# A change to a kernel

A Trainium2 kernel in Tile for eight cores. Each change is traced through the code before it is run; then its result is given, and at the end why.

## The inputs

From the reference program:

~~~python
kernel_name = 'mk_adj_resnorm_d4_adj_256_d4dc5c'
~~~

The reference program's inputs, by name, type and shape, before any split over the cores:

~~~text
x: bfloat16 [4096, 256]
adj: bfloat16 [4096, 4096]
L0_gnn_Wqkv: bfloat16 [256, 768]
L0_gnn_bqkv: bfloat16 [768]
L0_gnn_Wout: bfloat16 [256, 256]
L0_gnn_bout: bfloat16 [256]
L0_gnn_graph_bias: bfloat16 [1, 1, 1]
L1_gnn_W: bfloat16 [256, 256]
L1_gnn_a: bfloat16 [512]
L2_gnn_W: bfloat16 [256, 256]
L2_gnn_b: bfloat16 [256]
L3_gnn_W: bfloat16 [256, 256]
~~~

## The kernel

This version passes the check below.

~~~python
from concourse import bass, mybir, masks
BF = mybir.dt.bfloat16
F32 = mybir.dt.float32
I32 = mybir.dt.int32
ALU = mybir.AluOpType
ACTF = mybir.ActivationFunctionType
AX = mybir.AxisListType
EPS = 1e-5
D_LO, D_HI = 1e-25, 1e30
AB_HI = 30.0
T = 4
R = 8
KV = 516
GROUP = [list(range(R))]
def input_shard_spec():
    return {"adj": (("core_a", "core_b", "hbm"), None)}
def kernel(tc, ins, outs):
    nc = tc.nc
    pid = nc.sync.partition_id()
    pidv = nc.vector.partition_id()
    out = outs[0]
    with tc.sbuf_pool(name="keep", bufs=1) as keep, tc.sbuf_pool(name="work", bufs=2) as work:
        ET = mybir.EngineType
        early = tc.manual_schedule(engines={ET.PE, ET.Activation, ET.DVE, ET.Pool, ET.SP})
        early.__enter__()
        nc.scalar.preload_act_table_set("natural_log_exp_and_others")
        xo = keep.tile([128, T, 256], BF, name="xo")
        nc.sync.dma_start(out=xo[:], in_=ins["x"][bass.ds(pid * 512, 512), :].rearrange("(t p) d -> p t d", p=128))
        wqkv = keep.tile([128, 2, 768], BF, name="wqkv")
        bqk = keep.tile([128, 4], BF, name="bqk")
        bvr = keep.tile([1, 256], BF, name="bvr")
        gb = keep.tile([128, 1], BF, name="gb")
        ident = keep.tile([128, 128], BF, name="ident")
        qblk = keep.tile([128, 2, T, 2, 128], BF, name="qblk")
        a12 = keep.tile([128, 2, 2], BF, name="a12")
        a12s = keep.tile([128, 4], BF, name="a12s")
        bias0 = keep.tile([128, 256], BF, name="bias0")
        bias2 = keep.tile([128, 256], BF, name="bias2")
        wout = keep.tile([128, 2, 256], BF, name="wout")
        w1 = keep.tile([128, 2, 260], BF, name="w1")
        w2n = keep.tile([128, 2, 256], BF, name="w2n")
        w3 = keep.tile([128, 2, 256], BF, name="w3")
        eps = keep.tile([128, 1], F32, name="eps")
        nc.vector.memset(eps[:], EPS)
        onesc = keep.tile([128, 1], BF, name="onesc")
        nc.vector.memset(onesc[:], 1.0)
        onesr = keep.tile([1, 128], BF, name="onesr")
        nc.vector.memset(onesr[:], 1.0)
        bqkf = keep.tile([128, 4], F32, name="bqkf")
        gbf = keep.tile([128, 1], F32, name="gbf")
        adjT = [keep.tile([128, R, 512], BF, name=f"adjT{t}") for t in range(T)]
        kvs_all = keep.tile([128, T, KV], BF, name="kvs")
        kvs = [kvs_all[:, t, :] for t in range(T)]
        kva = [keep.tile([128, R, KV], BF, name=f"kva{t}") for t in range(T)]
        s1 = [keep.tile([128, 259], BF, name=f"s1_{t}") for t in range(T)]
        e1 = [keep.tile([128, R, 260], BF, name=f"e1_{t}") for t in range(T)]
        s2 = [keep.tile([128, 258], BF, name=f"s2_{t}") for t in range(T)]
        s3 = [keep.tile([128, 256], BF, name=f"s3_{t}") for t in range(T)]
        s4 = [keep.tile([128, 256], BF, name=f"s4_{t}") for t in range(T)]
        cb = keep.tile([128, 512], F32, name="cb")
        eb = keep.tile([128, 512], BF, name="eb")
        xb = keep.tile([128, T, 256], F32, name="xb")
        xn = keep.tile([128, T, 256], BF, name="xn")
        x2p = keep.tile([128, T, 256], F32, name="x2p")
        deg = keep.tile([128, T], F32, name="deg")
        dinv = keep.tile([128, T], F32, name="dinv")
        dinv2 = keep.tile([128, T], F32, name="dinv2")
        av = keep.tile([128, T], F32, name="av")
        w2T = keep.tile([128, 2, 256], BF, name="w2T")
        wa1r = keep.tile([128, 2, 2, 128], BF, name="wa1r")
        bad = keep.tile([128, T], F32, name="bad")
        flag = keep.tile([1, 1], I32, name="flag")
        shared = [a[:] for g in (kva, e1) for a in g]
        adjq = ins["adj"].rearrange("(q p) c -> q p c", p=128)
        outv = out[:, :].rearrange("(r t p) f -> t p r f", r=R, p=128)
        def gather(dst, src, cc, k):
            dst = dst[:, :, 0:src.shape[-1]]
            inc = cc.remote_dma_broadcast_einops(dst, src[:], remote_sem=cc.sems[k], repeat="R p f -> S p R f")
            cc.wait_inc(cc.sems[k], inc, acquire=[dst])
        def rsqrt(o, i, bias):
            nc.scalar.activation(o, i, ACTF.Ln, bias=bias)
            nc.scalar.activation(o, o, ACTF.Exp, scale=-0.5)
        def ln_tiles():
            return work.tile([128, 6], F32, name="st"), work.tile([128, 2], F32, name="mv"), work.tile([128, 1], F32, name="rs")
        def layernorm(src_ap, dst):
            st, mv, rs = ln_tiles()
            nc.vector.bn_stats(out=st[:], in_=src_ap)
            nc.vector.bn_aggr(out=mv[:], in_=st[:])
            rsqrt(rs[:], mv[:, 1:2], eps[:])
            nc.vector.tensor_scalar(out=dst, in0=src_ap, scalar1=mv[:, 0:1], scalar2=rs[:], op0=ALU.subtract, op1=ALU.mult)
        def transposed_stages(psum, src_bf):
            tp = psum.tile([128, 2, 128], BF, name="xtp", tag="ep", bufs=1)
            for k in range(2):
                nc.tensor.transpose(tp[:, k, :], src_bf[:, k * 128:(k + 1) * 128], ident[:])
            yield
            xt = work.tile([128, 2, 128], BF, name="xt")
            nc.scalar.copy(xt[:], tp[:])
            return xt
        def transposed(psum, src_bf, tag="ep"):
            tp = psum.tile([128, 2, 128], BF, name="xtp", tag=tag, bufs=2 if tag == "tp" else 1)
            for k in range(2):
                nc.tensor.transpose(tp[:, k, :], src_bf[:, k * 128:(k + 1) * 128], ident[:])
            xt = work.tile([128, 2, 128], BF, name="xt")
            nc.scalar.copy(xt[:], tp[:])
            return xt
        def accumulators(psa):
            return [psa.tile([128, 512], F32, name="accs", tag=f"accs{q}", bufs=1) for q in range(T)]
        def l0_head(acc, t, slow):
            a4 = acc[:, 0:260].rearrange("p (h c) -> p h c", h=4)
            den = work.tile([128, 4], F32, name="den")
            rc = work.tile([128, 4], F32, name="rc")
            nc.vector.reciprocal(rc[:], a4[:, :, 64])
            nc.vector.tensor_copy(den[:], a4[:, :, 64])
            if not slow:
                nc.vector.tensor_copy(deg[:, t:t + 1], acc[:, 260:261])
            o = work.tile([128, 4, 64], BF, name="o")
            nc.vector.tensor_tensor(out=o[:], in0=a4[:, :, 0:64], in1=rc[:].unsqueeze(2).to_broadcast([128, 4, 64]), op=ALU.mult)
            return den, o
        def l0_epilogue(ps, den, o, t, slow, cc):
            ot = yield from transposed_stages(ps, o[:].rearrange("p h c -> p (h c)"))
            yield
            py = ps.tile([128, 256], F32, name="py", tag="ep", bufs=1)
            for k in range(2):
                nc.tensor.matmul(py[:], lhsT=ot[:, k, :], rhs=wout[:, k, :], start=(k == 0), stop=(k == 1))
            yield
            y = work.tile([128, 256], F32, name="y")
            nc.vector.tensor_tensor(out=y[:], in0=py[:], in1=xb[:, t, :], op=ALU.add)
            yield
            st, mv, rs = ln_tiles()
            nc.vector.bn_stats(out=st[:], in_=y[:])
            nc.vector.bn_aggr(out=mv[:], in_=st[:])
            yield
            yield
            nc.scalar.activation(rs[:], mv[:, 1:2], ACTF.Ln, bias=eps[:])
            yield
            nc.scalar.activation(rs[:], rs[:], ACTF.Exp, scale=-0.5)
            yield
            nc.vector.tensor_scalar(out=xn[:, t, :], in0=y[:], scalar1=mv[:, 0:1], scalar2=rs[:], op0=ALU.subtract, op1=ALU.mult)
            yield
            yield
            x1T = yield from transposed_stages(ps, xn[:, t, :])
            yield
            pw = ps.tile([128, 386], F32, name="pw", tag="ep", bufs=1)
            for k in range(2):
                nc.tensor.matmul(pw[:, 0:258], lhsT=x1T[:, k, :], rhs=w1[:, k, 0:258], start=(k == 0), stop=False, skip_group_check=True)
            for k in range(2):
                nc.tensor.matmul(pw[:, 256:258], lhsT=x1T[:, k, :], rhs=w1[:, k, 258:260], start=False, stop=(k == 1), skip_group_check=True)
            if not slow:
                for k in range(2):
                    for x in range(2):
                        nc.tensor.matmul(pw[:, 258:386], lhsT=wa1r[:, k, x, :], rhs=x1T[:, k, :], start=False, stop=(k == 1 and x == 1), skip_group_check=True)
            yield
            c = slice(t * 128, (t + 1) * 128)
            if slow:
                nc.vector.tensor_copy(av[:, t:t + 1], pw[:, 256:257])
                nc.vector.tensor_copy(s1[t][:, 256:257], onesc[:])
                nc.vector.tensor_copy(s1[t][:, 257:258], pw[:, 257:258])
                nc.vector.tensor_copy(s1[t][:, 0:256], pw[:, 0:256])
            else:
                B = work.tile([128, 1], F32, name="B")
                nc.scalar.activation(B[:], pw[:, 257:258], ACTF.Exp)
                nc.scalar.activation(s1[t][:, 256:257], pw[:, 257:258], ACTF.Exp)
                nc.scalar.activation(eb[:, c], pw[:, 258:386], ACTF.Exp, scale=-0.8)
                nc.vector.tensor_copy(s1[t][:, 257:258], pw[:, 257:258])
                nc.vector.tensor_scalar(out=s1[t][:, 0:256], in0=pw[:, 0:256], scalar1=B[:], scalar2=None, op0=ALU.mult)
            nc.vector.tensor_tensor(out=s1[t][:, 258:259], in0=pw[:, 257:258], in1=s1[t][:, 257:258], op=ALU.subtract)
            gather(e1[t], s1[t], cc, 4 + t)
            if not slow:
                ok = work.tile([128, 6], F32, name="ok")
                nc.vector.tensor_scalar(out=cb[:, c], in0=pw[:, 258:386], scalar1=-0.8, scalar2=None, op0=ALU.mult)
                nc.vector.tensor_copy(ok[:, 4:6], pw[:, 256:258])
                yield
                nc.gpsimd.tensor_tensor(out=ok[:, 4:6], in0=ok[:, 4:6], in1=ok[:, 4:6], op=ALU.mult)
                nc.gpsimd.tensor_scalar(out=ok[:, 4:6], in0=ok[:, 4:6], scalar1=AB_HI * AB_HI, scalar2=None, op0=ALU.is_lt)
                hi = work.tile([128, 4], F32, name="hi")
                nc.gpsimd.tensor_scalar(out=hi[:], in0=den[:], scalar1=D_HI, scalar2=None, op0=ALU.is_lt)
                nc.gpsimd.tensor_scalar(out=ok[:, 0:4], in0=den[:], scalar1=D_LO, scalar2=None, op0=ALU.is_gt)
                nc.gpsimd.tensor_tensor(out=ok[:, 0:4], in0=ok[:, 0:4], in1=hi[:], op=ALU.mult)
                nc.gpsimd.tensor_tensor(out=ok[:, 0:2], in0=ok[:, 0:2], in1=ok[:, 2:4], op=ALU.mult)
                nc.gpsimd.tensor_tensor(out=ok[:, 0:2], in0=ok[:, 0:2], in1=ok[:, 4:6], op=ALU.mult)
                nc.gpsimd.tensor_tensor(out=ok[:, 0:1], in0=ok[:, 0:1], in1=ok[:, 1:2], op=ALU.mult)
                nc.gpsimd.tensor_scalar(out=bad[:, t:t + 1], in0=ok[:, 0:1], scalar1=-1.0, scalar2=1.0, op0=ALU.mult, op1=ALU.add)
            yield
        def l1_epilogue(ps, acc, t, cc):
            rc = work.tile([128, 1], F32, name="rc1")
            nc.vector.reciprocal(rc[:], acc[:, 256:257])
            y = work.tile([128, 256], F32, name="y")
            nc.vector.scalar_tensor_tensor(out=y[:], in0=acc[:, 0:256], scalar=rc[:], in1=xn[:, t, :], op0=ALU.mult, op1=ALU.add)
            st, mv, rs = ln_tiles()
            nc.vector.bn_stats(out=st[:], in_=y[:])
            nc.vector.bn_aggr(out=mv[:], in_=st[:])
            yield
            rsqrt(rs[:], mv[:, 1:2], eps[:])
            yield
            nc.vector.tensor_scalar(out=xn[:, t, :], in0=y[:], scalar1=mv[:, 0:1], scalar2=rs[:], op0=ALU.subtract, op1=ALU.mult)
            yield
            x2T = transposed(ps, xn[:, t, :], "tp")
            yield
            pz = ps.tile([128, 256], F32, name="pz", tag=("acc", "ep")[t % 2], bufs=1)
            for k in range(2):
                nc.tensor.matmul(pz[:], lhsT=x2T[:, k, :], rhs=w2T[:, k, :], start=(k == 0), stop=(k == 1))
            yield
            nc.vector.tensor_scalar(out=s2[t][:, 0:256], in0=pz[:], scalar1=dinv2[:, t:t + 1], scalar2=None, op0=ALU.mult)
            nc.gpsimd.tensor_copy(s2[t][:, 256:258], bad[:, t:t + 1].to_broadcast([128, 2]))
            gather(kva[t], s2[t], cc, 8 + t)
            nc.gpsimd.tensor_tensor(out=x2p[:, t, :], in0=xn[:, t, :], in1=bias2[:], op=ALU.add)
            yield
        def l2_epilogue(ps, acc, t, cc):
            y = work.tile([128, 256], F32, name="y")
            nc.vector.scalar_tensor_tensor(out=y[:], in0=acc[:, 0:256], scalar=dinv2[:, t:t + 1], in1=x2p[:, t, :], op0=ALU.mult, op1=ALU.add)
            st, mv, rs = ln_tiles()
            nc.vector.bn_stats(out=st[:], in_=y[:])
            nc.vector.bn_aggr(out=mv[:], in_=st[:])
            rsqrt(rs[:], mv[:, 1:2], eps[:])
            nc.vector.tensor_scalar(out=xn[:, t, :], in0=y[:], scalar1=mv[:, 0:1], scalar2=rs[:], op0=ALU.subtract, op1=ALU.mult)
            yield
            yield
            yield
            yield
            x3T = transposed(ps, xn[:, t, :], "tp")
            yield
            yield
            pz = ps.tile([128, 256], F32, name="pz", tag=("acc", "ep")[t % 2], bufs=1)
            for k in range(2):
                nc.tensor.matmul(pz[:], lhsT=x3T[:, k, :], rhs=w3[:, k, :], start=(k == 0), stop=(k == 1))
            nc.vector.tensor_scalar(out=s3[t][:], in0=pz[:], scalar1=dinv[:, t:t + 1], scalar2=None, op0=ALU.mult)
            gather(e1[t], s3[t], cc, 12 + t)
            yield
        def l3_epilogue(ps, acc, t, cc):
            hr = work.tile([128, 256], F32, name="hr")
            nc.scalar.activation(hr[:], acc[:, 0:256], ACTF.Relu, scale=dinv[:, t:t + 1])
            y = work.tile([128, 256], F32, name="y")
            nc.vector.tensor_tensor(out=y[:], in0=hr[:], in1=xn[:, t, :], op=ALU.add)
            layernorm(y[:], s4[t][:])
            gather(kva[t], s4[t], cc, 16 + t)
            nc.sync.dma_start(out=outv[t], in_=kva[t][:, :, 0:256])
            yield
        def propagate(ps, psa, src, epilogue, cc, active, advance, middle=None):
            acc = accumulators(psa)
            def part(t, q, last=False):
                for r in range(R):
                    nc.tensor.matmul(acc[q][:, 0:256], lhsT=adjT[t][:, r, q * 128:(q + 1) * 128], rhs=src[t][:, r, 0:256], start=(t == 0 and r == 0), stop=(t == T - 1 and r == R - 1))
                    if r % 4 == 3:
                        advance()
            for t, q in ((0, 0), (0, 1), (1, 0), (1, 1), (0, 2), (0, 3)):
                part(t, q)
            if middle:
                middle()
            for q in range(T):
                if q >= 2:
                    part(1, q)
                for t in range(2, T):
                    part(t, q)
                active.append(epilogue(ps, acc[q], q, cc))
        def sum_flags(ps):
            pfl = ps.tile([1, R], F32, name="pfl", tag="ep", bufs=1)
            for t in range(T):
                nc.tensor.matmul(pfl[:], lhsT=onesc[:], rhs=kva[t][:, :, 256], start=(t == 0), stop=(t == T - 1))
            fl = work.tile([1, 1], F32, name="fl")
            nc.vector.tensor_reduce(out=fl[:], in_=pfl[:], op=ALU.add, axis=AX.X)
            nc.vector.tensor_copy(flag[:], fl[:])
        def tail_layers(ps, psa, cc, active, advance, middle=None):
            propagate(ps, psa, kva, l2_epilogue, cc, active, advance)
            propagate(ps, psa, e1, l3_epilogue, cc, active, advance, middle)
            while active:
                advance()
        def slow_path():
            with (tc.psum_pool(name="ps", bufs=2) as ps, tc.psum_pool(name="psa", bufs=1) as psa,
                  tc.sbuf_pool(name="slow", bufs=1) as sl,
                  tc.collective(replica_groups=GROUP, shared_outs=shared, sems=20) as cc):
                na = sl.tile([128, R, T, 128], BF, name="na")
                mk = sl.tile([128, R, T, 128], BF, name="mk")
                s = sl.tile([128, T, R, 128], F32, name="s")
                p = sl.tile([128, T, R, 128], BF, name="p")
                ones = sl.tile([128, 128], BF, name="ones")
                nc.vector.memset(ones[:], 1.0)
                def chunks():
                    for t in range(T):
                        for g in (0, 4):
                            yield t, g, s[:, t, g:g + 4, :], na[:, g:g + 4, t, :], mk[:, g:g + 4, t, :]
                def masked(sc, mc, big):
                    pen = sl.tile([128, 4, 128], F32, name="pen", bufs=2)
                    nc.vector.tensor_scalar(out=pen[:], in0=mc, scalar1=big, scalar2=-big, op0=ALU.mult, op1=ALU.add)
                    nc.vector.tensor_tensor(out=sc, in0=sc, in1=mc, op=ALU.mult)
                    nc.vector.tensor_tensor(out=sc, in0=sc, in1=pen[:], op=ALU.add)
                def softmax_sum(acc_ap, rhs):
                    m = sl.tile([128, 1], F32, name="m")
                    flat = s[:].rearrange("p t r c -> p (t r c)")
                    nc.vector.tensor_reduce(out=m[:], in_=flat, op=ALU.max, axis=AX.X)
                    nm = sl.tile([128, 1], F32, name="nm")
                    nc.vector.tensor_scalar(out=nm[:], in0=m[:], scalar1=-1.0, scalar2=None, op0=ALU.mult)
                    for t in range(T):
                        nc.scalar.activation(p[:, t], s[:, t], ACTF.Exp, bias=nm[:])
                    for t in range(T):
                        tp = ps.tile([128, R, 128], BF, name="ptp", tag="tp")
                        for r in range(R):
                            nc.tensor.transpose(tp[:, r, :], p[:, t, r, :], ident[:])
                        pT = sl.tile([128, R, 128], BF, name="pT", bufs=2)
                        nc.vector.tensor_copy(pT[:], tp[:])
                        for r in range(R):
                            nc.tensor.matmul(acc_ap, lhsT=pT[:, r, :], rhs=rhs(t, r), start=(t == 0 and r == 0), stop=(t == T - 1 and r == R - 1), skip_group_check=True)
                def drain(gen):
                    for _ in gen:
                        pass
                for t in range(T):
                    gather(kva[t], kvs[t], cc, t)
                for q in range(T):
                    nc.sync.dma_start(out=na[:].rearrange("p r t c -> p (r t c)"), in_=adjq[q])
                    nc.vector.tensor_scalar(out=mk[:], in0=na[:], scalar1=0.0, scalar2=None, op0=ALU.not_equal)
                    o4 = sl.tile([128, 260], F32, name="o4")
                    for hd in range(4):
                        pr, hh = hd // 2, hd % 2
                        for t, g, sc, nac, mc in chunks():
                            S = psa.tile([128, 4, 128], F32, name="Sq", tag="accs0")
                            for r in range(4):
                                nc.tensor.matmul(S[:, r, :], lhsT=qblk[:, pr, q, hh, :], rhs=kva[t][:, g + r, pr * 128:(pr + 1) * 128], start=True, stop=True, skip_group_check=True)
                            gba = sl.tile([128, 4, 128], F32, name="gba", bufs=2)
                            nc.vector.tensor_scalar(out=gba[:], in0=nac, scalar1=gbf[:], scalar2=None, op0=ALU.mult)
                            nc.vector.scalar_tensor_tensor(out=sc, in0=S[:], scalar=0.125, in1=gba[:], op0=ALU.mult, op1=ALU.add)
                            masked(sc, mc, 1e9)
                        acc = psa.tile([128, 512], F32, name="acch", tag="accs1")
                        softmax_sum(acc[:, 0:65], lambda t, r: kva[t][:, r, 256 + hd * 65:256 + (hd + 1) * 65])
                        nc.vector.tensor_copy(o4[:, hd * 65:(hd + 1) * 65], acc[:, 0:65])
                    den, o = l0_head(o4, q, True)
                    drain(l0_epilogue(ps, den, o, q, True, cc))
                bf = sl.tile([128, T, R, 2], F32, name="bf")
                for t in range(T):
                    nc.vector.tensor_copy(bf[:, t], e1[t][:, :, 257:259])
                for q in range(T):
                    nc.sync.dma_start(out=na[:].rearrange("p r t c -> p (r t c)"), in_=adjq[q])
                    nc.vector.tensor_scalar(out=mk[:], in0=na[:], scalar1=0.0, scalar2=None, op0=ALU.is_gt)
                    own = mk[:, bass.ds(pidv, 1), q, :]
                    nc.vector.tensor_tensor(out=own, in0=own, in1=ident[:].unsqueeze(1), op=ALU.max)
                    for t, g, sc, nac, mc in chunks():
                        S = psa.tile([128, 4, 128], F32, name="bq", tag="accs0")
                        for r in range(4):
                            for x in range(2):
                                dg = sl.tile([128, 128], BF, name="dg", bufs=2)
                                nc.vector.tensor_scalar(out=dg[:], in0=ident[:], scalar1=bf[:, t, g + r, x:x + 1], scalar2=None, op0=ALU.mult)
                                nc.tensor.matmul(S[:, r, :], lhsT=ones[:], rhs=dg[:], start=(x == 0), stop=(x == 1), skip_group_check=True)
                        z = sl.tile([128, 4, 128], F32, name="z", bufs=2)
                        nc.vector.tensor_scalar(out=z[:], in0=S[:], scalar1=av[:, q:q + 1], scalar2=None, op0=ALU.add)
                        nc.vector.scalar_tensor_tensor(out=sc, in0=z[:], scalar=0.2, in1=z[:], op0=ALU.mult, op1=ALU.max)
                        masked(sc, mc, 9e15)
                    acc = psa.tile([128, 512], F32, name="acch", tag="accs1")
                    softmax_sum(acc[:, 0:257], lambda t, r: e1[t][:, r, 0:257])
                    h1 = sl.tile([128, 257], F32, name="h1", tag=f"h1_{q}")
                    nc.vector.tensor_copy(h1[:], acc[:, 0:257])
                    drain(l1_epilogue(ps, h1, q, cc))
                active = []
                def advance():
                    for a in list(active):
                        drain(a)
                        active.remove(a)
                tail_layers(ps, psa, cc, active, advance)
        with tc.psum_pool(name="ps", bufs=2) as ps, tc.collective(replica_groups=GROUP, shared_outs=shared, sems=20) as cc:
            psa_open = tc.psum_pool(name="psa", bufs=1, reuse_waits="tile")
            with tc.sbuf_pool(name="m0p", bufs=1) as m0p:
                m0 = [m0p.tile([128, R, 512], BF, name=f"m0_{t}") for t in range(T)]
                fac = {}
                bbs = {}
                def factors_sum(t):
                    bbs[t] = work.tile([128, R], F32, name="bb", tag=f"bb{t}", bufs=1)
                    nc.vector.tensor_tensor(out=bbs[t][:], in0=e1[t][:, :, 257], in1=e1[t][:, :, 258], op=ALU.add)
                def factors(t):
                    if t not in bbs:
                        factors_sum(t)
                    bb = bbs[t]
                    Ff = work.tile([128, R], F32, name="Ff", tag=f"Ff{t}", bufs=1)
                    nc.scalar.activation(Ff[:], bb[:], ACTF.Exp, scale=-0.8)
                    lf = work.tile([128, R], F32, name="lf", tag=f"lf{t}", bufs=1)
                    nc.vector.tensor_scalar(out=lf[:], in0=bb[:], scalar1=-0.8, scalar2=None, op0=ALU.mult)
                    fac[t] = (Ff, lf)
                with tc.sbuf_pool(name="l0", bufs=1) as l0, tc.psum_pool(name="pss", bufs=2) as pss:
                    anat = [l0.tile([128, R, T, 128], BF, name="anat", tag="anat", bufs=2) for q in range(T)]
                    def load_adj(eng, q):
                        eng.dma_start(out=anat[q][:].rearrange("p r t c -> p (r t c)"), in_=adjq[q])
                    nc.scalar.dma_start(out=wqkv[:], in_=ins["L0_gnn_Wqkv"].rearrange("(k p) n -> p k n", p=128))
                    with nc.allow_non_contiguous_dma(reason="small vectors"):
                        nc.scalar.dma_start(out=bqk[:], in_=ins["L0_gnn_bqkv"][0:512].rearrange("(c p) -> p c", p=128))
                        nc.scalar.dma_start(out=bvr[:], in_=ins["L0_gnn_bqkv"][512:768].rearrange("(o n) -> o n", o=1))
                        nc.scalar.dma_start(out=gb[:], in_=ins["L0_gnn_graph_bias"].rearrange("a b c -> a (b c)").to_broadcast([128, 1]))
                    load_adj(nc.sync, 0)
                    nc.sync.dma_start(out=w1[:, :, 0:256], in_=ins["L1_gnn_W"].rearrange("(k p) n -> p k n", p=128))
                    nc.sync.dma_start(out=w2n[:], in_=ins["L2_gnn_W"].rearrange("(k p) n -> p k n", p=128))
                    with nc.allow_non_contiguous_dma(reason="small vector"):
                        nc.sync.dma_start(out=a12s[:], in_=ins["L1_gnn_a"].rearrange("(c p) -> p c", p=128))
                    masks.make_identity(nc, ident[:])
                    nc.vector.memset(qblk[:], 0.0)
                    nc.vector.memset(kvs_all[:, :, 256:516].rearrange("p t (h c) -> p t h c", h=4)[:, :, :, 64:65], 1.0)
                    wps = ps.tile([128, 512], F32, name="wps", tag="ep", bufs=1)
                    for _ in range(7):
                        nc.tensor.matmul(wps[:], lhsT=qblk[:, 0, 0, 0, :], rhs=qblk[:, 0, 0:2, :, :], start=True, stop=True)
                    xoT = l0.tile([128, 2, 512], BF, name="xoT")
                    for k in range(2):
                        tp = ps.tile([128, 512], BF, name="tp0", tag="tp")
                        for t in range(T):
                            nc.tensor.transpose(tp[:, t * 128:(t + 1) * 128], xo[:, t, k * 128:(k + 1) * 128], ident[:])
                        (nc.vector.tensor_copy if k == 0 else nc.scalar.copy)(xoT[:, k, :], tp[:])
                    nc.vector.tensor_copy(bqkf[:], bqk[:])
                    nc.vector.tensor_copy(gbf[:], gb[:])
                    steps = [(q, t) for q in range(T) for t in range(T)]
                    items = [(q, t, r) for (q, t) in steps for r in range(0, R, 2)]
                    tps, ees, nzs, mms, Ss, pes, pms, accs = {}, {}, {}, {}, {}, {}, {}, {}
                    PE_BIAS = (6,)
                    gbi = l0.tile([128, 2, 128], BF, name="gbi")
                    for i in range(2):
                        nc.vector.tensor_scalar(out=gbi[:, i, :], in0=ident[:], scalar1=gbf[:], scalar2=8.0, op0=ALU.mult, op1=ALU.mult)
                    def b_transpose(n):
                        if n < len(steps):
                            q, t = steps[n]
                            tps[n] = ps.tile([128, R, 128], BF, name="tpa", tag="tp")
                            for r in range(R):
                                nc.tensor.transpose(tps[n][:, r, :], anat[q][:, r, t, :], ident[:])
                    def b_copy(n):
                        if n < len(steps):
                            q, t = steps[n]
                            nc.vector.tensor_copy(adjT[t][:, :, q * 128:(q + 1) * 128], tps[n][:])
                    def b_exp(n):
                        if n < len(steps):
                            ees[n] = l0.tile([128, 6, 128], BF, name="ee", bufs=2)
                            nc.scalar.activation(ees[n][:, 0:6, :], tps[n][:, 0:6, :], ACTF.Exp, scale=gbf[:])
                    def b_nonzero(n):
                        if n < len(steps):
                            q, t = steps[n]
                            nzs[n] = l0.tile([128, R, 128], BF, name="nz", bufs=2)
                            nc.vector.tensor_scalar(out=nzs[n][:], in0=adjT[t][:, :, q * 128:(q + 1) * 128], scalar1=0.0, scalar2=None, op0=ALU.not_equal)
                    def b_mask(n):
                        if n < len(steps):
                            mms[n] = l0.tile([128, 6, 128], BF, name="mm", bufs=2)
                            nc.vector.tensor_tensor(out=mms[n][:, 0:6, :], in0=ees.pop(n)[:, 0:6, :], in1=nzs[n][:, 0:6, :], op=ALU.mult)
                    def b_mask1(n):
                        q, t = steps[n]
                        qc = slice(q * 128, (q + 1) * 128)
                        nc.gpsimd.tensor_scalar(out=m0[t][:, :, qc], in0=adjT[t][:, :, qc], scalar1=0.0, scalar2=None, op0=ALU.is_gt)
                    def own_mask1(n):
                        q, t = steps[n]
                        if t == q:
                            own = m0[t][:, bass.ds(pidv, 1), q * 128:(q + 1) * 128]
                            nc.vector.tensor_tensor(out=own, in0=own, in1=ident[:].unsqueeze(1), op=ALU.max)
                    def scores(n):
                        if n < len(items):
                            q, t, r = items[n]
                            Ss[n] = pss.tile([128, 4, 2, 128], F32, name="S", tag="S", bufs=2)
                            if r in PE_BIAS:
                                for i in range(2):
                                    for hh in range(2):
                                        nc.tensor.matmul(Ss[n][:, 2 * hh:2 * hh + 2, i, :], lhsT=anat[q][:, r + i, t, :], rhs=gbi[:], start=(i == 0), stop=False, skip_group_check=True)
                            for i in range(2):
                                for pr in range(2):
                                    for hh in range(2):
                                        pp = slice(hh * 64, hh * 64 + 64)
                                        nc.tensor.matmul(Ss[n][:, 2 * hh + pr, i, :], lhsT=kva[t][pp, r + i, pr * 128:(pr + 1) * 128], rhs=qblk[pp, pr, q, hh, :], start=(r not in PE_BIAS), stop=True, skip_group_check=True)
                    def expo(n):
                        pes[n] = l0.tile([128, 4, 2, 128], BF, name="pe", bufs=3)
                        nc.scalar.activation(pes[n][:], Ss.pop(n)[:], ACTF.Exp, scale=0.125)
                    def mask(n):
                        q, t, r = items[n]
                        pms[n] = l0.tile([128, 4, 2, 128], BF, name="pm", bufs=4)
                        nc.vector.tensor_tensor(out=pms[n][:], in0=pes.pop(n)[:], in1=(nzs if r in PE_BIAS else mms)[n // 4][:, r:r + 2, :].unsqueeze(1).to_broadcast([128, 4, 2, 128]), op=ALU.mult)
                    def values(n):
                        q, t, r = items[n]
                        if t == 0 and r == 0:
                            accs[q] = ps.tile([128, 261], F32, name="acc", tag="acc", bufs=1)
                        acc, pm = accs[q], pms.pop(n)
                        for i in range(2):
                            first, last = (t == 0 and r + i == 0), (t == T - 1 and r + i == R - 1)
                            for hd in range(4):
                                nc.tensor.matmul(acc[:, hd * 65:(hd + 1) * 65], lhsT=pm[:, 2 * (hd % 2) + hd // 2, i, :], rhs=kva[t][:, r + i, 256 + hd * 65:256 + (hd + 1) * 65], start=(first and hd == 0), stop=last, skip_group_check=True)
                            nc.tensor.matmul(acc[:, 260:261], lhsT=adjT[t][:, r + i, q * 128:(q + 1) * 128], rhs=onesc[:], start=False, stop=last, skip_group_check=True)
                    pk0 = pss.tile([128, 2, 128], F32, name="pk0", tag="S", bufs=2)
                    pkr = pss.tile([128, 2, 512], F32, name="pkr", tag="S", bufs=2)
                    def keys(dst, c0, c1):
                        for pr in range(2):
                            for k in range(2):
                                nc.tensor.matmul(dst[:, pr, 0:c1 - c0], lhsT=wqkv[:, k, 256 + pr * 128:256 + (pr + 1) * 128], rhs=xoT[:, k, c0:c1], start=(k == 0), stop=(k == 1), skip_group_check=True)
                    def key_bias(src, t0, t1):
                        for pr in range(2):
                            nc.vector.tensor_scalar(out=kvs_all[:, t0:t1, pr * 128:(pr + 1) * 128], in0=src[:, pr, 0:(t1 - t0) * 128].rearrange("p (t c) -> p t c", t=t1 - t0), scalar1=bqkf[:, 2 + pr:3 + pr], scalar2=None, op0=ALU.add)
                    def own_v(t, tag):
                        pv = ps.tile([128, 256], F32, name="pv", tag=tag, bufs=1)
                        for k in range(2):
                            nc.tensor.matmul(pv[:], lhsT=xoT[:, k, t * 128:(t + 1) * 128], rhs=wqkv[:, k, 512:768], start=(k == 0), stop=False)
                        nc.tensor.matmul(pv[:], lhsT=onesr[:], rhs=bvr[:], start=False, stop=True)
                        v4 = kvs[t][:, 256:516].rearrange("p (h c) -> p h c", h=4)
                        nc.scalar.copy(v4[:, :, 0:64], pv[:].rearrange("p (h c) -> p h c", h=4))
                    def own_q(q0, q1):
                        n = (q1 - q0) * 128
                        for pr in range(2):
                            pq = ps.tile([128, q1 - q0, 128], F32, name="pq", tag="acc" if q0 + pr == 0 else "ep", bufs=1)
                            for k in range(2):
                                nc.tensor.matmul(pq[:], lhsT=wqkv[:, k, pr * 128:(pr + 1) * 128], rhs=xoT[:, k, q0 * 128:q1 * 128], start=(k == 0), stop=(k == 1))
                            yield
                            for hh in range(2):
                                pp = slice(hh * 64, hh * 64 + 64)
                                if pr == 0:
                                    nc.vector.tensor_scalar(out=qblk[pp, pr, q0:q1, hh, :], in0=pq[pp, :, :], scalar1=bqkf[pp, pr:pr + 1], scalar2=None, op0=ALU.add)
                                else:
                                    nc.scalar.activation(qblk[pp, pr, q0:q1, hh, :], pq[pp, :, :], ACTF.Identity, bias=bqkf[pp, pr:pr + 1])
                            yield
                            if pr == 0:
                                yield
                    keys(pk0, 0, 128)
                    key_bias(pk0, 0, 1)
                    own_v(0, "ep")
                    gather(kva[0], kvs[0], cc, 0)
                    for _ in own_q(0, 1):
                        pass
                    keys(pkr, 128, 512)
                    key_bias(pkr, 1, 4)
                    for t in range(1, T):
                        own_v(t, ("acc", "ep")[t % 2])
                        gather(kva[t], kvs[t], cc, t)
                    b_transpose(0)
                    b_exp(0)
                    b_copy(0)
                    b_nonzero(0)
                    b_mask(0)
                    scores(0)
                    b_transpose(1)
                    load_adj(nc.gpsimd, 1)
                    with nc.allow_non_contiguous_dma(reason="small vectors"):
                        nc.gpsimd.dma_start(out=bias0[:], in_=ins["L0_gnn_bout"].rearrange("(o n) -> o n", o=1).to_broadcast([128, 256]))
                        nc.gpsimd.dma_start(out=bias2[:], in_=ins["L2_gnn_b"].rearrange("(o n) -> o n", o=1).to_broadcast([128, 256]))
                    nc.gpsimd.dma_start(out=wout[:], in_=ins["L0_gnn_Wout"].rearrange("(k p) n -> p k n", p=128))
                    nc.gpsimd.dma_start(out=w3[:], in_=ins["L3_gnn_W"].rearrange("(k p) n -> p k n", p=128))
                    def later_weights():
                        yield from own_q(1, T)
                        for t in range(T):
                            nc.gpsimd.tensor_tensor(out=xb[:, t, :], in0=xo[:, t, :], in1=bias0[:], op=ALU.add)
                        nc.vector.tensor_copy(a12[:], a12s[:].rearrange("p (s k) -> p k s", s=2))
                        w1T = l0.tile([128, 2, 256], BF, name="w1T")
                        for (src, dst) in ((w1, w1T), (w2n, w2T)):
                            tp = ps.tile([128, 2, 256], BF, name="tpw", tag="ep", bufs=1)
                            for a in range(2):
                                for b in range(2):
                                    nc.tensor.transpose(tp[:, b, a * 128:(a + 1) * 128], src[:, a, b * 128:(b + 1) * 128], ident[:])
                            yield
                            nc.vector.tensor_copy(dst[:], tp[:])
                            yield
                            if src is w1:
                                yield
                        for k in range(2):
                            pa = ps.tile([128, 2], F32, name="pa", tag="ep", bufs=1)
                            for c in range(2):
                                nc.tensor.matmul(pa[:], lhsT=w1T[:, c, k * 128:(k + 1) * 128], rhs=a12[:, c, :], start=(c == 0), stop=(c == 1))
                            yield
                            nc.vector.tensor_copy(w1[:, k, 256:258], pa[:])
                            nc.vector.tensor_tensor(out=w1[:, k, 258:260], in0=pa[:], in1=w1[:, k, 256:258], op=ALU.subtract)
                            for x in range(2):
                                nc.vector.tensor_copy(wa1r[:, k, x, :], w1[:, k, 256 + 2 * x:257 + 2 * x].to_broadcast([128, 128]))
                            if k == 0:
                                yield
                    load_adj(nc.sync, 2)
                    load_adj(nc.sync, 3)
                    extra = None
                    def finish_values(m):
                        values(m)
                        q = items[m][0]
                        if m % 16 == 15:
                            return l0_epilogue(ps, *l0_head(accs[q], q, False), q, False, cc)
                    for n, (q, t, r) in enumerate(items):
                        st, i = n // 4, n % 4
                        scores(n + 1)
                        expo(n)
                        fresh = finish_values(n - 2) if n > 1 else None
                        if i == 0:
                            b_copy(st + 1)
                            if st > 3:
                                own_mask1(st - 4)
                        mask(n)
                        if i == 1:
                            b_transpose(st + 2)
                            b_nonzero(st + 1)
                        elif i == 2:
                            b_exp(st + 1)
                        elif i == 3:
                            b_mask(st + 1)
                            b_mask1(st)
                        if n == 55:
                            factors_sum(0)
                            factors_sum(1)
                        if n == 58:
                            factors(0)
                            factors(1)
                        if n == 2:
                            fresh = later_weights()
                        if fresh:
                            for _ in extra or ():
                                pass
                            extra = fresh
                        elif extra:
                            next(extra, None)
                    for _ in extra:
                        pass
                    finish_values(len(items) - 2)
                    last = finish_values(len(items) - 1)
                def degree_scales():
                    rsqrt(dinv[:], deg[:], 0.0)
                    yield
                    zz = work.tile([128, T], F32, name="zz")
                    nc.vector.tensor_scalar(out=zz[:], in0=deg[:], scalar1=0.0, scalar2=None, op0=ALU.is_equal)
                    dd = work.tile([128, T], F32, name="dd")
                    nc.vector.tensor_tensor(out=dd[:], in0=deg[:], in1=zz[:], op=ALU.add)
                    yield
                    rsqrt(dd[:], dd[:], 0.0)
                    yield
                    yield
                    nc.vector.tensor_scalar(out=zz[:], in0=zz[:], scalar1=-1.0, scalar2=1.0, op0=ALU.mult, op1=ALU.add)
                    nc.vector.tensor_tensor(out=dinv2[:], in0=dd[:], in1=zz[:], op=ALU.mult)
                with tc.sbuf_pool(name="l1", bufs=1, reuse_waits="tile") as l1:
                    psa = psa_open.__enter__()
                    acc = accumulators(psa)
                    def on_act(r, k):
                        return r % 3 == 1 and (k >= late or k % 2)
                    def prepare(k):
                        t, r, q0, q1 = tasks[k]
                        if t not in fac:
                            factors(t)
                        c, n = slice(q0 * 128, q1 * 128), (q1 - q0) * 128
                        pf = l1.tile([128, 2, n], BF, name="pf", tag="pf", bufs=5)
                        for i in range(2):
                            if on_act(r + i, k):
                                rl = l1.tile([128, n], F32, name="rl", tag="rl", bufs=2)
                                nc.scalar.activation(rl[:], cb[:, c], ACTF.Relu, bias=fac[t][1][:, r + i:r + i + 1])
                                nc.scalar.activation(pf[:, i, :], rl[:], ACTF.Exp)
                            elif r + i == 6:
                                nc.gpsimd.tensor_scalar(out=pf[:, i, :], in0=eb[:, c], scalar1=fac[t][0][:, r + i:r + i + 1], scalar2=1.0, op0=ALU.mult, op1=ALU.max)
                        return pf
                    def products(t, r2, q0, q1, pm):
                        for r in (r2, r2 + 1):
                            for q in range(q0, q1):
                                nc.tensor.matmul(acc[q][:, 0:257], lhsT=pm[:, r - r2, (q - q0) * 128:(q - q0 + 1) * 128], rhs=e1[t][:, r, 0:257], start=(t == 0 and r == 0), stop=(t == T - 1 and r == R - 1))
                    active = [last]
                    def staged(gen, delay):
                        for _ in range(delay):
                            yield
                        yield from gen
                    def advance():
                        for g in list(active):
                            try:
                                next(g)
                            except StopIteration:
                                active.remove(g)
                    pairs = range(0, R, 2)
                    tasks = [(0, r, 0, 3) for r in pairs] + [(1, r, 0, 3) for r in (0, 2)]
                    late = len(tasks)
                    tasks += [(0, r, 3, 4) for r in pairs] + [(1, r, 3, 4) for r in (0, 2)] + [(1, r, 0, 4) for r in (4, 6)]
                    tasks += [(t, r, 0, 2) for t in (2, 3) for r in pairs]
                    half = len(tasks)
                    tasks += [(t, r, 2, 4) for t in (2, 3) for r in pairs]
                    pfs, masked = {}, []
                    def apply_mask(t, r, q0, q1, pf):
                        c = slice(q0 * 128, q1 * 128)
                        pm = l1.tile([128, 2, (q1 - q0) * 128], BF, name="pm1", tag="pm1", bufs=4)
                        nc.vector.tensor_tensor(out=pm[:], in0=pf[:], in1=m0[t][:, r:r + 2, c], op=ALU.mult)
                        return t, r, q0, q1, pm
                    for _ in range(2):
                        advance()
                    for k, task in enumerate(tasks):
                        if k == late:
                            while active:
                                advance()
                            active.append(degree_scales())
                            own_mask1(len(steps) - 1)
                        for a in range(k, min(k + 3, len(tasks) if k >= late else late)):
                            if a not in pfs:
                                pfs[a] = prepare(a)
                        t, r, q0, q1 = task
                        c, n, pf = slice(q0 * 128, q1 * 128), (q1 - q0) * 128, pfs.pop(k)
                        pfs[k] = None
                        for i in range(2):
                            if not on_act(r + i, k) and r + i != 6:
                                nc.vector.tensor_scalar(out=pf[:, i, :], in0=eb[:, c], scalar1=fac[t][0][:, r + i:r + i + 1], scalar2=1.0, op0=ALU.mult, op1=ALU.max)
                                advance()
                        if k:
                            masked.append(apply_mask(*unmasked))
                            advance()
                        if len(masked) > 1:
                            products(*masked.pop(0))
                        unmasked = (t, r, q0, q1, pf)
                        if k == half + 1:
                            active += [staged(l1_epilogue(ps, acc[0], 0, cc), 2), staged(l1_epilogue(ps, acc[1], 1, cc), 4)]
                    masked.append(apply_mask(*unmasked))
                    while masked:
                        products(*masked.pop(0))
                    active += [l1_epilogue(ps, acc[2], 2, cc), l1_epilogue(ps, acc[3], 3, cc)]
            tail_layers(ps, psa, cc, active, advance, lambda: sum_flags(ps))
            psa_open.__exit__(None, None, None)
            early.__exit__(None, None, None)
        need = nc.values_load(flag[0:1, 0:1], min_val=0, max_val=4096)
        with tc.If(need > 0):
            slow_path()
~~~

## The check

Each version is built for the chip and then run in the instruction-level simulator with its race detector on. The run must end, and the outputs must be finite and agree with the reference within bounds. A version can fail by a data race, a semaphore race, a deadlock, NaN or inf, wrong values, a read of memory that it has not written, or a refusal by the build. The simulator fills memory that was never written with NaN and refuses most reads of bytes that still belong to an earlier tile. Tile gives a tile its slot at its first write; tiles of one tag take their slots in the order in which the code first writes them, while other ready work may be reordered; a deadlock over slots is found when the kernel is built.

## Change 1, to the kernel above

~~~diff
--- before.py
+++ after.py
@@ -124,6 +124,10 @@
                 nc.tensor.matmul(py[:], lhsT=ot[:, k, :], rhs=wout[:, k, :], start=(k == 0), stop=(k == 1))
             yield
             y = work.tile([128, 256], F32, name="y")
+            if t == T - 1:
+                yield
+                yield
+                yield
             nc.vector.tensor_tensor(out=y[:], in0=py[:], in1=xb[:, t, :], op=ALU.add)
             yield
             st, mv, rs = ln_tiles()
@@ -181,25 +185,46 @@
                 nc.gpsimd.tensor_tensor(out=ok[:, 0:1], in0=ok[:, 0:1], in1=ok[:, 1:2], op=ALU.mult)
                 nc.gpsimd.tensor_scalar(out=bad[:, t:t + 1], in0=ok[:, 0:1], scalar1=-1.0, scalar2=1.0, op0=ALU.mult, op1=ALU.add)
             yield
-        def l1_epilogue(ps, acc, t, cc):
+        def l1_epilogue(ps, acc, t, cc, spread=False):
+            rest = range(2 if spread else 1)
             rc = work.tile([128, 1], F32, name="rc1")
             nc.vector.reciprocal(rc[:], acc[:, 256:257])
+            if spread:
+                yield
             y = work.tile([128, 256], F32, name="y")
             nc.vector.scalar_tensor_tensor(out=y[:], in0=acc[:, 0:256], scalar=rc[:], in1=xn[:, t, :], op0=ALU.mult, op1=ALU.add)
+            if spread:
+                yield
             st, mv, rs = ln_tiles()
             nc.vector.bn_stats(out=st[:], in_=y[:])
+            if spread:
+                yield
             nc.vector.bn_aggr(out=mv[:], in_=st[:])
-            yield
-            rsqrt(rs[:], mv[:, 1:2], eps[:])
-            yield
+            for _ in rest:
+                yield
+            nc.scalar.activation(rs[:], mv[:, 1:2], ACTF.Ln, bias=eps[:])
+            if spread:
+                yield
+            nc.scalar.activation(rs[:], rs[:], ACTF.Exp, scale=-0.5)
+            for _ in rest:
+                yield
             nc.vector.tensor_scalar(out=xn[:, t, :], in0=y[:], scalar1=mv[:, 0:1], scalar2=rs[:], op0=ALU.subtract, op1=ALU.mult)
-            yield
-            x2T = transposed(ps, xn[:, t, :], "tp")
-            yield
+            for _ in rest:
+                yield
+            tp = ps.tile([128, 2, 128], BF, name="xtp", tag="tp", bufs=2)
+            for k in range(2):
+                nc.tensor.transpose(tp[:, k, :], xn[:, t, k * 128:(k + 1) * 128], ident[:])
+            if spread:
+                yield
+            x2T = work.tile([128, 2, 128], BF, name="xt")
+            nc.scalar.copy(x2T[:], tp[:])
+            for _ in rest:
+                yield
             pz = ps.tile([128, 256], F32, name="pz", tag=("acc", "ep")[t % 2], bufs=1)
             for k in range(2):
                 nc.tensor.matmul(pz[:], lhsT=x2T[:, k, :], rhs=w2T[:, k, :], start=(k == 0), stop=(k == 1))
-            yield
+            for _ in rest:
+                yield
             nc.vector.tensor_scalar(out=s2[t][:, 0:256], in0=pz[:], scalar1=dinv2[:, t:t + 1], scalar2=None, op0=ALU.mult)
             nc.gpsimd.tensor_copy(s2[t][:, 256:258], bad[:, t:t + 1].to_broadcast([128, 2]))
             gather(kva[t], s2[t], cc, 8 + t)
@@ -643,10 +668,10 @@
                             except StopIteration:
                                 active.remove(g)
                     pairs = range(0, R, 2)
-                    tasks = [(0, r, 0, 3) for r in pairs] + [(1, r, 0, 3) for r in (0, 2)]
+                    tasks = [(0, r, 0, 3) for r in pairs] + [(1, r, 0, 3) for r in (0, 2)] + [(2, r, 0, 2) for r in (0, 2)]
                     late = len(tasks)
                     tasks += [(0, r, 3, 4) for r in pairs] + [(1, r, 3, 4) for r in (0, 2)] + [(1, r, 0, 4) for r in (4, 6)]
-                    tasks += [(t, r, 0, 2) for t in (2, 3) for r in pairs]
+                    tasks += [(2, r, 0, 2) for r in (4, 6)] + [(3, r, 0, 2) for r in pairs]
                     half = len(tasks)
                     tasks += [(t, r, 2, 4) for t in (2, 3) for r in pairs]
                     pfs, masked = {}, []
@@ -680,7 +705,7 @@
                             products(*masked.pop(0))
                         unmasked = (t, r, q0, q1, pf)
                         if k == half + 1:
-                            active += [staged(l1_epilogue(ps, acc[0], 0, cc), 2), staged(l1_epilogue(ps, acc[1], 1, cc), 4)]
+                            active += [staged(l1_epilogue(ps, acc[0], 0, cc, True), 2), staged(l1_epilogue(ps, acc[1], 1, cc, True), 4)]
                     masked.append(apply_mask(*unmasked))
                     while masked:
                         products(*masked.pop(0))
~~~

### Trace

1. Hunks in order.
 - l0_epilogue: three extra yields for `t == T - 1`, between `y = work.tile(...)` and the add that reads `py` (tag "ep") and `xb`.
 - l1_epilogue: a `spread` flag adds yields. `rsqrt` and `transposed` are written out inline, with the same tags ("tp", bufs=2; work "xt").
 - tasks: (2,0,0,2) and (2,2,0,2) move before `late`, so `late` goes from 6 to 8. Touches `e1[2]`, `m0[2]` and `fac[2]`.
 - The tasks before `half` lose those two entries.
 - The epilogues for tiles 0 and 1 now pass `True`. Touches work tags rc1, y, st, mv, rs, xt (two slots each) and the time of `gather(kva[t], s2[t], cc, 8 + t)`.

2. First hunk. Is the "ep" bank or `y` taken by another tile during the three yields? Before `late` only `last` is active, and the task loop takes nothing from "ep". `y` gets its slot at its first write, after the yields. `while active: advance()` at `k == late` finishes this epilogue before task 8 reads `eb` columns 384:512, and tasks 0 to 7 use only columns 0:384. Closed.

3. Moved tasks: accumulation order.
 - q=0,1 see t=0 for all r, then (1,0), (1,2), (2,0), (2,2), (1,4), (1,6), (2,4), (2,6), then t=3.
 - `start=(t == 0 and r == 0)` is still first and `stop=(t == T - 1 and r == R - 1)` is still last.
 - q=3 first meets (0,0,3,4) at k=8.
 - Lengths: late = 8, half = 8 + 8 + 2 + 4 = 22, total 30. `half` was 6 + 8 + 8 = 22 as well. Closed.

4. Moved tasks: inputs. `prepare(6)` runs at k=4 and calls `factors(2)`, which reads `e1[2][:, :, 257]`. Was that gather issued? The epilogue for q=2 becomes `extra` at n=49, and `for _ in extra: pass` ends it inside the l0 block. The tiles are bb2, Ff2 and lf2, each with its own tag. `m0[2]` columns 0:256 come from `b_mask1` at steps 2 and 6. `own_mask1` acts only for t == q, so it is not needed there. All of it is written beforehand.

5. The "pf" slots (bufs=5). Which tiles are first written early? From `late` on, pairs r=0, 4, 6 are written in `prepare` and r=2 in the loop. First writes around the changed list run 8, 10, 11, 9, 12, 14, 15, 13, 16, 17, 18, 20, 21, 19.
 - Tile 18 is written at step 16. Five writes back is tile 14, whose `apply_mask` is at step 15.
 - Tile 17 is written at step 15 and needs tile 12, done at step 13.
 - Tile 21 is written at step 19 and needs tile 13, done at step 14.
 
 No slot is asked for too soon.

6. How many advances do the spread epilogues get before tail_layers? They join at the end of k = half + 1 = 23, after `products` of task 21, so acc[0] and acc[1] are complete. Tasks 24 to 29 have r = 4, 6, 0, 2, 4, 6. Each task advances once after `apply_mask`, plus once per r+i that is neither `on_act` (1, 4, 7) nor 6.
 - k=24 (4, 5): 2
 - k=25 (6, 7): 1
 - k=26 (0, 1): 2
 - k=27 (2, 3): 3
 - k=28 (4, 5): 2
 - k=29 (6, 7): 1
 
 The sum is 11, and nothing advances after the loop until `propagate`.

7. Segments of l1_epilogue with spread: 1 reciprocal, 2 y, 3 bn_stats, 4 bn_aggr, 5 empty, 6 Ln, 7 Exp, 8 empty, 9 `tensor_scalar` into xn (last read of y, mv and rs), 10 empty, 11 transposes, 12 copy, 13 empty, 14 pz matmuls, 15 empty, 16 s2 and gather. After 11 calls, epilogue 0 (delay 2) has finished segment 9, and epilogue 1 (delay 4) segment 7. The old form had six segments, so 11 calls ended both: the gathers came at calls 8 and 10.

8. Slots of "y" when epilogues 2 and 3 join without a delay. On call 12, the first in `propagate`, `advance` runs in list order: epilogue 0 segment 10 (empty), epilogue 1 segment 8 (empty), epilogue 2 segment 1 (rc1, y, stats), then epilogue 3 segment 1. The tiles of y are first written in the order 0, 1, 2, 3, with two slots from `work` (bufs=2).
 - Epilogue 2 can take tile 0's slot: its last reader was emitted at call 11.
 - Epilogue 3 needs epilogue 1's slot. Is epilogue 1's last read of y already emitted? No: it is in segment 9, at call 13.

9. Can that later read run first? Both are VectorE instructions: `scalar_tensor_tensor(out=y...)` of epilogue 3 and `nc.vector.tensor_scalar(out=xn[:, t, :], in0=y[:] ...)` of epilogue 1. The block runs under `tc.manual_schedule` with ET.DVE among its engines; its body is not printed, but its name and the hand placement of the yields indicate that each engine keeps written order. The Trainium skill's PSUM page states that the VectorE queue is strict FIFO. So the y write waits for a release that needs an instruction behind it in the same queue. `mv` has the same conflict in the same segment. No other engine can free the slot: a cycle over slots, which the build detects.

10. A second consequence of step 6. `part(0, 0)` in `propagate` reads `src[t][:, r, 0:256]`, which is `kva[0]`, right after call 11. Epilogue 0's gather into `kva[0]` is emitted at call 18 and epilogue 1's into `kva[1]` at call 20. Each part makes two advances, so the parts (0,0), (0,1) and (1,0) are written before `kva[0]` is refilled. They would multiply by the layer 0 keys that still fill those columns. The contents are finite and written, hence wrong values, and peers' broadcasts into the same bytes could also meet these reads. No line drains `active` between the task loop and `tail_layers`.

11. Remaining operands. The inlined transposes write a BF16 PSUM tile from a BF16 source, and `nc.scalar.copy` reads PSUM into SBUF, the same operations as in `transposed`. Nothing illegal here.

12. Weighing. The task move and the l0 yields hold. The longer epilogues do not fit into 11 advances. Two faults follow: the slot cycle on y, which comes at build time if VectorE keeps written order, and the read of `kva[0]` before its gather, which would give wrong values on any schedule that got as far as running. The first is met earlier. The forecast is a deadlock found by the build, with wrong values as the alternative if the builder reorders VectorE work.

Verdict before the run: it deadlocks (chance of passing: 4 in 100).

### Result

The version deadlocked.

~~~text
concourse.bass_interp.DeadlockException: Deadlock detected!
Tile y_2801 (needed by I-2802, InstTensorScalarPtr from kernel.py::195) is waiting for a slot of tag 'y' (without tag= or offset=, a tile's tag is its name) of pool 'work' (bufs=2); all of that tag's slots are held by y_2738, y_2792.
If the tiles on a line above must be live at the same time, raise bufs= for their tag or give some of them another tag.
Core 0, ins I-2806, InstBNStats from kernel.py::199 deadlocked waiting for instruction I-2802, InstTensorScalarPtr from kernel.py::195 to complete in instruction I-2806
Core 0, ins I-2807, InstBNStatsAggregate from kernel.py::202 deadlocked waiting for instruction I-2806, InstBNStats from kernel.py::199 to complete in instruction I-2807
Core 0, ins I-2815, InstTensorScalarPtr from kernel.py::211 deadlocked waiting for instruction I-2807, InstBNStatsAggregate from kernel.py::202 to start in instruction I-2815
Core 0, ins I-2818, InstActivation from kernel.py::205 deadlocked waiting for instruction I-2807, InstBNStatsAggregate from kernel.py::202 to complete in instruction I-2818
Core 0, ins I-2819, InstActivation from kernel.py::208 deadlocked waiting for instruction I-2818, InstActivation from kernel.py::205 to complete in instruction I-2819
Core 0, ins I-2825, InstTensorCopy from kernel.py::220 deadlocked waiting for instruction I-2819, InstActivation from kernel.py::208 to start in instruction I-2825
Core 0, ins I-2826, InstTensorScalarPtr from kernel.py::211 deadlocked waiting for instruction I-2815, InstTensorScalarPtr from kernel.py::211 to start in instruction I-2826
Core 0, ins I-2827, InstTensorScalarPtr from kernel.py::211 deadlocked waiting for instruction I-2807, InstBNStatsAggregate from kernel.py::202 to complete in instruction I-2827
Core 0, ins I-2827, InstTensorScalarPtr from kernel.py::211 deadlocked waiting for instruction I-2819, InstActivation from kernel.py::208 to complete in instruction I-2827
[cut]
~~~

## Trying a fix

Steps 8 and 9 found it: `y_2801` at line 195 is likely epilogue 3's, `y_2738` epilogue 1's, whose read at line 211 is queued behind I-2807. Step 10 adds `kva[0]` and `kva[1]` read too early. Ending both spread epilogues before the others join cures both.

~~~diff
--- before.py
+++ after.py
@@ -710,4 +710,6 @@
                     while masked:
                         products(*masked.pop(0))
+                    while active:
+                        advance()
                     active += [l1_epilogue(ps, acc[2], 2, cc), l1_epilogue(ps, acc[3], 3, cc)]
             tail_layers(ps, psa, cc, active, advance, lambda: sum_flags(ps))
~~~

The drain writes the last reads of both `y` tiles and the gathers into `kva[0]` and `kva[1]` before epilogues 2 and 3 and before `propagate`. All products are already written, and epilogues 0 and 1 use two slots of each work tag and separate banks for `pz`. Epilogues 2 and 3 still reach their gathers at call 6, before `part(2, 0)`. The remaining risk is a fault in the moved tasks, hidden by the deadlock, but their slots and inputs recount cleanly. Chance of passing: 91 in 100.

The patched version passed the check.

The run confirms that the patched version builds and passes, on the simulator and not on a chip. The drain cures the slot cycle and the early reads of `kva[0]` and `kva[1]`. Every spread yield stays, but the last segments of epilogues 0 and 1 no longer interleave with epilogues 2 and 3. By the code, the same drain before the last `while masked` loop is another place, which no run tested. The try says that the drain writes the last reads of both `y` tiles, but epilogue 0's is already written at call 11; only epilogue 1's, at call 13, falls within the drain. The printed numbers bear out which epilogue is which. They count tiles and instructions in written order: from y_2792, epilogue 2's, nine numbers lead to y_2801, epilogue 3's, and after I-2807 come four matmuls, epilogue 0's tile and two transposes, so that I-2815 is epilogue 1's read. The remaining holder, y_2738, is then epilogue 1's.

## Why change 1 failed

A tile waits for a slot until the last reader of an earlier holder is done. On one engine that keeps written order, this reader has to be written before the write that reuses the slot. The message bears this out, since a VectorE instruction there waits for an earlier one to start. Before the change each epilogue had six segments, so the eleven calls ended both before epilogues 2 and 3 joined.

On a chip. The build stops while the instructions are being ordered, so no program exists and nothing reaches a chip.

The trace in hindsight. Steps 6 to 9 decided it and hold: eleven calls, writes at call 12, reader at call 13. Step 10 leaves out part (1,1): epilogue 1's gather comes at call 20, inside part (0,2), so (1,1) also reads `kva[1]` before its refill. Four parts are affected, two on each buffer.

Step 9 rested on the unprinted body of `manual_schedule`, and the message settles that doubt. The `mv` conflict and the early `kva` reads of step 10 were not reached in the failing version. The patched version does not have the early reads, because it drains `active` before `tail_layers`; there the gathers still fall at calls 18 and 20, both within the drain, which begins at call 12. Whether peers' broadcasts would meet those reads stays open.

To carry over. When yields are added to a generator that fixes the order on an engine, count the calls left before the next generators of the same pool tag start, and check that no slot's last reader is queued behind the write that reuses the slot, or behind work that waits for it. On one engine that keeps written order, this reader must be written first; on another engine it may be written later, if nothing ahead of it waits for that write. Check in the same count that each refill of a buffer is written before the reads that need it.
